# A change to a kernel

A Trainium2 kernel in raw Bass. Each change is traced through the code before it is run; then its result is given, and at the end why.

## The inputs

From the reference program:

~~~python
kernel_name = 'mk_seq_postln_d1_jaxref_r8_66d5f3'
~~~

The reference program's inputs, by name, type and shape:

~~~text
L0_attn_x: float32 [2, 2048, 128]
L0_attn_ln_gamma: float32 [128]
L0_attn_ln_beta: float32 [128]
L0_attn_in_proj_w: float32 [512, 128]
L0_attn_conv_w: float32 [256, 1, 4]
L0_attn_conv_b: float32 [256]
L0_attn_x_proj_w: float32 [96, 256]
L0_attn_dt_proj_w: float32 [256, 64]
L0_attn_dt_proj_b: float32 [256]
L0_attn_A_log: float32 [256, 16]
L0_attn_D: float32 [256]
L0_attn_out_proj_w: float32 [128, 256]
L0_ffn_Wg: float32 [128, 8]
L0_ffn_bg: float32 [8]
L0_ffn_W1: float32 [8, 128, 512]
L0_ffn_b1: float32 [8, 512]
L0_ffn_W2: float32 [8, 512, 128]
L0_ffn_b2: float32 [8, 128]
~~~

## The kernel

This version passes the check below. Parts that the changes do not touch are left out, as marked.

~~~python
from contextlib import ExitStack
import concourse.bass as bass
from concourse import mybir
ALU = mybir.AluOpType
ACT = mybir.ActivationFunctionType
BF16 = mybir.dt.bfloat16
F32 = mybir.dt.float32
U32 = mybir.dt.uint32
AX_X = mybir.AxisListType.X
P = 128
B, L, D = 2, 2048, 128
DI, N, RANK, TAPS = 256, 16, 64, 4
E, H = 8, 512
T = 512
UNITS = B * L // T
TT = T // P
HALVES = DI // P
CH = P // N
QUADS = 8
HK = H // P
NTOK = B * L
MAXT = 2 * NTOK // P + E
# ... lines 23 to 25 left out
class Unit:
    def __init__(self, i, k):
        self.i, self.k, self.b = i, k, k % 2
    def value(self, per_unit, plus):
        fixed = per_unit * self.k + plus
        if self.i is None:
            return fixed
        assert fixed > 0
        return self.i * (2 * per_unit) + fixed
    def chunk(self, plus=0):
        c = self.k // 2 + plus
        return c if self.i is None else self.i + c
    def next(self):
        return Unit(self.i, self.k + 1)
    def prev(self):
        return Unit(self.i, self.k - 1)
class Tile:
    def __init__(self, i, k):
        self.i, self.k, self.ring = i, k, k % 4
    def value(self, plus, scale=1):
        fixed = scale * (self.k + plus)
        if self.i is None:
            return fixed
        assert fixed > 0
        return self.i * (4 * scale) + fixed
# ... lines 51 to 53 left out
    def at(self, size=1):
        fixed = self.k * size
        return bass.ds(fixed if self.i is None else self.i * (4 * size) + fixed, size)
    def back(self, lag):
        return Tile(self.i, self.k - lag)
def mamba_moe(nc, consts, spare_rows, spill, row_list, results, x, ln_gamma, ln_beta, in_proj_w, conv_w, conv_b, x_proj_w, dt_proj_w, dt_proj_b,
              A_log, Dskip, out_proj_w, Wg, bg, W1, b1, W2, b2, out):
    with ExitStack() as ctx:
        def sb(name, shape, dt=F32):
            return ctx.enter_context(nc.sbuf_tensor(name, shape, dt))
        def sem(name):
            return ctx.enter_context(nc.semaphore(name))
        def after(eng, semaphore, value):
            if isinstance(value, int) and value <= 0:
                return
            eng.wait_ge(semaphore, value)
        ident = sb("ident", [P, P])
        sel = sb("sel", [96, 4, P], BF16)
        fold = sb("fold", [P, 160])
        wtapT = sb("wtapT", [P, HALVES, TAPS, P])
        wzT = sb("wzT", [P, HALVES, P])
        woutT = sb("woutT", [P, HALVES, D])
# ... lines 76 to 80 left out
        bet = sb("bet", [P, 1])
        cw = sb("cw", [P, HALVES, TAPS])
# ... lines 83 to 88 stand in the diff
        ones = sb("ones", [P, P], BF16)
        w1_sb = sb("w1_sb", [P, E, H])
        w2_sb = sb("w2_sb", [P, E, HK, D])
# ... lines 92 to 97 left out
        xin = [sb(f"xin{b}", [P, TT, D]) for b in range(B)]
        hT = [sb(f"hT{b}", [P, T + TAPS - 1]) for b in range(B)]
        uc = [sb(f"uc{b}", [P, HALVES, T]) for b in range(B)]
        sz = [sb(f"sz{b}", [P, HALVES, T]) for b in range(B)]
        Brep = [sb(f"Brep{b}", [P, T]) for b in range(B)]
        Crep = [sb(f"Crep{b}", [P, T]) for b in range(B)]
        dparts = [sb(f"dparts{b}", [96, HALVES * 4, T], BF16) for b in range(B)]
        uparts = [sb(f"uparts{b}", [96, HALVES * 4, T], BF16) for b in range(B)]
# ... lines 106 to 108 left out
        veps = sb("veps", [P, TT])
        rstd = sb("rstd", [P, TT])
        xdbl = sb("xdbl", [RANK + 2 * N, T])
        pre = sb("pre", [P, 4, T])
        t1, t2 = pre[:, 0:2, :], pre[:, 2:4, :]
# ... lines 114 to 129 left out
        yg = sb("yg", [P, HALVES, T])
# ... lines 131 to 158 left out
        tiles = sb("tiles", [P, E])
# ... lines 160 to 165 left out
        etab = sb("etab", [P, MAXT], U32)
# ... lines 167 to 187 left out
        xcomb = pre[:, 0:2, :].rearrange("p b (t d) -> p b t d", t=TT)
        total = t3[:].rearrange("p b (t d) -> p b t d", t=TT)
# ... lines 190 to 203 stand in the diff
        s_pe = sem("weights_evacuated")
        s_negA = sem("negA_done")
        s_zero = sem("dve_constants")
        s_x = [sem(f"x_loaded{b}") for b in range(B)]
        s_parts = [sem(f"parts_loaded{b}") for b in range(B)]
# ... lines 209 to 215 stand in the diff
        s_pos = sem("list_places")
        s_scat = [sem(f"rows_listed{b}") for b in range(B)]
# ... lines 218 to 239 left out
        s_fst = sem("front_stats")
        s_fag = sem("front_aggr")
        s_fve = sem("front_veps")
        s_frs = sem("front_rstd")
        s_xh = sem("xhat_done")
        s_ff = sem("front_bank_filled")
        s_fd = sem("front_bank_drained")
# ... lines 247 to 249 left out
        s_e = sem("e_done")
        s_1pe = sem("one_plus_e")
# ... lines 252 to 261 left out
        s_dr = sem("delta_rep_filled")
        s_ur = sem("du_rep_filled")
        s_ex = sem("decay_done")
        s_bu = sem("inflow_done")
        s_sc = sem("scan_done")
# ... lines 267 to 274 stand in the diff
        s_cst = sem("ln1_stats")
        s_cag = sem("ln1_aggr")
# ... lines 277 to 281 left out
        s_gex = sem("gate_exp")
        s_fs2 = sem("ln2_stats")
        s_fa2 = sem("ln2_aggr")
        s_fv2 = sem("ln2_veps")
        s_fr2 = sem("ln2_rstd")
        s_fin = sem("fin_done")
# ... lines 288 to 292 left out
        AHEAD = 12
# ... lines 294 to 303 left out
        def _(sp):
            def passed(semaphore, value):
                after(sp, semaphore, value)
# ... lines 307 to 314 stand in the diff
                    .then_inc(s_xr, 16)
            def replicate_bc(u):
                passed(s_fd, u.value(8, 6))
# ... lines 318 to 333 left out
            def spill_xn(u):
                passed(s_xn, u.value(1, 1))
                row = T * u.k if u.i is None else u.i * (2 * T) + T * u.k
# ... lines 337 to 343 stand in the diff
            sp.dma_start(cw[:], conv_w.rearrange("(h p) a k -> p h (a k)", p=P)).then_inc(s_w, 16)
            sp.dma_start(wxp_raw, x_proj_w).then_inc(s_w, 16)
# ... lines 346 to 350 left out
            for dst, src in ((cb, conv_b), (dtb, dt_proj_b), (dsk, Dskip)):
                sp.dma_start(dst[:], src.rearrange("(h p) -> p h", p=P)).then_inc(s_w, 16)
            sp.dma_start(kc[:], consts).then_inc(s_w2, 16)
# ... lines 354 to 361 stand in the diff
            for n in range(zeroed.shape[0]):
# ... lines 363 to 371 stand in the diff
                if has_next:
                    stack_parts(u.next())
# ... lines 374 to 379 left out
            sp.wait_ge(s_hc, 8 * UNITS)
            sp.wait_ge(s_st, 8 * UNITS)
            sp.dma_start(b1_rep, b1.rearrange("e h -> (e h)").partition_broadcast(P)).then_inc(s_bias, 16)
            sp.wait_ge(s_y, 8 * UNITS)
# ... lines 384 to 392 left out
            sp.wait_ge(s_lod, 2 * UNITS)
            def rows(u, plus=0):
                return bass.ds(plus + (T * u.k if u.i is None else u.i * (2 * T) + T * u.k), T)
            def load_sum(u):
# ... lines 397 to 399 left out
                if u.i is None and u.k == 0:
                    for s_ring in e_sc:
                        sp.wait_ge(s_ring, 4 * MAXT)
                for k in range(2):
                    sp.dma_start(ycomb[:, u.b, k],
                                 results[rows(u, NTOK * k), :].rearrange("(t p) d -> p t d", p=P)).then_inc(s_in, 16)
# ... lines 406 to 421 stand in the diff
            def link(ins):
                chain[0] += 1
                ins.then_inc(s_k, 1)
                pool.wait_ge(s_k, chain[0])
# ... lines 426 to 446 left out
            def power(out_, in_, ready, value, done):
                pool.wait_ge(ready, value)
                nc.gpsimd.tensor_tensor(out_, in_, minus_half[:], ALU.pow).then_inc(done, 1)
# ... lines 450 to 457 left out
            def low_delta(u):
                pool.wait_ge(s_r1, u.value(2, 1))
                pool.wait_ge(s_mid, u.value(2, 1))
                nc.gpsimd.tensor_tensor(dpart[2][:], t1[:], dpart[1][:], ALU.subtract).then_inc(s_lod, 2)
            def carry(n):
                return nc.gpsimd.tensor_tensor(carrier[:, n:n + 1], minus_half[:, 0:1], minus_half[:, 0:1], ALU.mult)
            def list_rows(u, t):
                if t == 0:
                    pool.wait_ge(s_pos, u.value(1, 1))
                    carry(8 + u.b)
                for k in range(2):
                    n = 2 * t + k
                    nc.gpsimd.indirect_dma_start(
# ... lines 471 to 488 stand in the diff
                        list_rows(u.prev(), t)
# ... lines 490 to 499 stand in the diff
                    unit(Unit(i, k), True, True)
            unit(last, True, False)
            times_c(last, 7)
# ... lines 503 to 521 left out
            def step(n, runs):
                if runs(0):
                    gather(n)
                if runs(7):
                    scatter(n.back(7))
# ... lines 527 to 537 stand in the diff
            pe.wait_ge(s_tap, 8)
            for h in range(HALVES):
                for k in range(TAPS):
# ... lines 541 to 547 left out
            nc.tensor.transpose(bank[4][:, 0:32], alog_raw, ident[0:32, 0:32]).then_inc(s_pT, 1)
            pe.wait_ge(s_pe, 7)
            pe.wait_ge(s_k, 14)
            def front_bank(u, use):
                after(pe, s_fd, u.value(8, use - 1))
                return fbanks[use % 2]
            def xhat_T(u):
                o = front_bank(u, 0)
                pe.wait_ge(s_xh, u.value(1, 1))
# ... lines 557 to 571 stand in the diff
                pe.wait_ge(s_silu, u.value(2, 2))
                for h in range(HALVES):
                    ins = nc.tensor.matmul(o[0:96, :], wxpT[:, h, :], uc[u.b][:, h, :], start=(h == 0), stop=(h == 1))
                ins.then_inc(s_ff, 1)
            def proj_dt(u, h):
# ... lines 577 to 610 stand in the diff
                for t in range(TT):
                    ins = nc.tensor.transpose(o[:, P * t:P * t + P], xn[:, t, :], ident[:])
                ins.then_inc(s_mf, 1)
            def logits(u):
# ... lines 615 to 617 left out
                ins.then_inc(s_mf, 1)
            def ranks(u):
                o = m_bank(u, "rank")
                pe.wait_ge(s_gate, u.value(GATE, 5))
                for t in range(TT + 1):
                    oo = o[:, E * t:E * t + E]
                    for s in range(t):
                        ins = nc.tensor.matmul(oo, ones[:], taken[:, s, :], start=(s == 0), stop=(t == TT and s == TT - 1))
# ... lines 626 to 654 stand in the diff
            pe.wait_ge(s_plan, 12)
            for n in range(3):
                c = min(P, LC - P * n)
                ins = nc.tensor.matmul(mbank[:, 0:MAXT], lists[0:c, n, :], pick[0:c, n, :], start=(n == 0), stop=(n == 2))
            ins.then_inc(s_pick, 1)
            def x_T(t):
# ... lines 661 to 668 stand in the diff
                                 w1_sb[:].rearrange("p e h -> p (e h)")[:, bass.ds(e * H, H)]).then_inc(e_h, 1)
            def hidden_T(t):
                pe.wait_ge(e_hb, t.value(1))
                after(pe, e_ge, t.value(-1))
                for k in range(HK):
# ... lines 674 to 681 stand in the diff
                    ins = nc.tensor.matmul(o_banks[t.ring % 2][:, 0:D], hTs[:, t.ring % 2, P * k:P * k + P],
# ... lines 683 to 697 stand in the diff
            act.wait_ge(s_pT, 1)
            for h in range(HALVES):
                nc.scalar.copy(wtapT[:, h].rearrange("p k c -> p (k c)"), bank[h][:]).then_inc(s_pe, 1)
            nc.scalar.copy(wzT[:].rearrange("p h c -> p (h c)"), bank[2][:, 0:256]).then_inc(s_pe, 1)
            nc.scalar.copy(woutT[:].rearrange("p h c -> p (h c)"), bank[2][:, 256:512]).then_inc(s_pe, 1)
# ... lines 703 to 705 left out
            def filled(u, use):
                act.wait_ge(s_ff, u.value(8, use + 1))
            def h_evac(u):
                nc.scalar.copy(hT[u.b][:, 0:TAPS - 1], hT[u.b][:, T:]).then_inc(s_carry, 1)
                act.wait_ge(s_carry, u.value(1, 1))
                filled(u, 0)
# ... lines 712 to 728 stand in the diff
                filled(u, 5)
                after(act, s_rep[1 - u.b], u.prev().chunk(1) * 256 if (u.i is not None or u.k) else 0)
                nc.scalar.copy(xdbl[:], fbanks[1][0:96, :]).then_inc(s_fd, 1)
            def dt_evac(u, h):
                filled(u, 6 + h)
                o = fbanks[h]
                nc.scalar.activation(t1[:, h, :], o[:], ACT.Abs, bias=dtb[:, h:h + 1]).then_inc(s_abs, 1)
                nc.scalar.activation(t4[:, h, :], o[:], ACT.Relu, bias=dtb[:, h:h + 1]).then_inc(s_fd, 1)
# ... lines 737 to 742 stand in the diff
            def hi_part(u, n):
                if n == 0:
                    after(act, s_parts[1 - u.b], u.prev().chunk(1) * 384 if (u.i is not None or u.k) else 0)
                act.wait_ge((s_delta, s_du)[n], u.value(1, 1))
                nc.scalar.copy((dpart, upart)[n][0][:], (t3, t4)[n][:]).then_inc(s_hi, 1)
            def mid_part(u, n):
                act.wait_ge(s_r1, u.value(2, n + 1))
                nc.scalar.copy((dpart, upart)[n][1][:], (t1, t2)[n][:]).then_inc(s_mid, 1)
            def decays(u, g):
                act.wait_ge(s_dr, u.value(32, g + 1))
                after(act, s_sc, u.value(32, g - 3))
                ch = tile_of(g // 4, g % 4)
                nc.scalar.activation(decay[:, g % 4, :], drep[g % 2][:], ACT.Exp, scale=negA[:, ch:ch + 1]).then_inc(s_ex, 1)
            def xnT_evac(u):
                act.wait_ge(s_mf, u.value(4, 2))
                nc.scalar.copy(xnT[:], mbank[:]).then_inc(s_md, 1)
# ... lines 759 to 780 stand in the diff
                for k in (1, 2):
                    unit(Unit(i, k), True, True)
# ... lines 783 to 798 left out
            act.wait_ge(s_y, 8 * UNITS)
            tile_steps(act, step)
        @block.vector
        def _(dve):
            nc.vector.memset(state[:], 0.0).then_inc(s_zero, 1)
            for b in range(B):
                nc.vector.memset(hT[b][:, T:], 0.0).then_inc(s_zero, 1)
            dve.wait_ge(s_w, 16 * 11)
            for h in range(HALVES):
                for k in range(TAPS):
# ... lines 809 to 814 stand in the diff
                    ins = nc.vector.bn_stats(st[:, t, :], src[:, t, :])
                ins.then_inc(s1, 1)
                dve.wait_ge(s1, u.value(1, 1))
                nc.vector.tensor_copy(zero2[:], zero2[:])
                for t in range(TT):
                    ins = nc.vector.bn_aggr(mvar[:, t, :], st[:, t, :])
                ins.then_inc(s2, 1)
                dve.wait_ge(s2, u.value(1, 1))
                nc.vector.tensor_scalar(ve[:], mvar[:, :, 1], eps, None, ALU.add).then_inc(s3, 1)
            def normalise(u, dst, src, mvar, rs, ready, done):
                dve.wait_ge(ready, u.value(1, 1))
                for t in range(TT):
                    ins = nc.vector.tensor_scalar(dst[:, t, :], src[:, t, :], mvar[:, t, 0:1], rs[:, t:t + 1],
                                                  ALU.subtract, ALU.mult)
                ins.then_inc(done, 1)
            def front_stats(u):
                dve.wait_ge(s_x[u.b], u.chunk(1) * 16)
                moments(u, xin[u.b], bst, mv, veps, 1e-6, s_fst, s_fag, s_fve)
# ... lines 833 to 841 stand in the diff
                dve.wait_ge(s_nc, u.value(1, 1))
                nc.vector.tensor_tensor(t3[:], t3[:], t2[:], ALU.subtract).then_inc(s_l1p, 1)
                dve.wait_ge(s_l1p, u.value(2, 1))
                nc.vector.tensor_tensor(t3[:], t3[:], t1[:], ALU.min).then_inc(s_l1p, 1)
                dve.wait_ge(s_l1p, u.value(2, 2))
                nc.vector.tensor_tensor(t3[:], t3[:], t4[:], ALU.add).then_inc(s_delta, 1)
            def delta_u(u):
                dve.wait_ge(s_delta, u.value(1, 1))
                nc.vector.tensor_tensor(t4[:], t3[:], uc[u.b][:], ALU.mult).then_inc(s_du, 1)
            def rest(u, n):
                dve.wait_ge(s_hi, u.value(2, n + 1))
                dst, src, part = ((t1, t3, dpart), (t2, t4, upart))[n]
                nc.vector.tensor_tensor(dst[:], src[:], part[0][:], ALU.subtract).then_inc(s_r1, 1)
            def low_du(u):
# ... lines 856 to 858 left out
            def inflows(u, g):
# ... lines 860 to 863 left out
                nc.vector.tensor_tensor(inflow[:, g % 2, :], urep[g % 2][:], Brep[u.b][:], ALU.mult).then_inc(s_bu, 1)
            def keep(u, q):
                dve.wait_ge(s_sc, u.value(32, 4 * q + 4))
                nc.vector.tensor_copy(state[:, u.b, q // 4, q % 4, :], hs[:, q % 2, :, T - 1]).then_inc(s_st, 1)
            def scan(u, g):
# ... lines 869 to 871 left out
                if j == 0:
                    after(dve, s_hc, u.value(8, q - 1))
                    after(dve, s_st, u.value(8, q - 1))
                nc.vector.tensor_tensor_scan(hs[:, q % 2, j, :], decay[:, j, :], inflow[:, g % 2, :],
# ... lines 876 to 885 stand in the diff
                nc.vector.scalar_tensor_tensor(res[:].rearrange("p t d -> p (t d)"),
                                               xres[:].rearrange("p t d -> p (t d)"), 2.0, mbank[:],
                                               ALU.mult, ALU.add).then_inc(s_md, 1)
# ... lines 889 to 891 left out
            def norm1(u):
                dve.wait_ge(s_spill, u.value(16, 16))
                normalise(u, xn, res, cmv, crstd, s_crs, s_xn)
            def at(u, n):
                return u.value(GATE, n)
            def gate(u):
                dve.wait_ge(s_mf, u.value(4, 3))
# ... lines 899 to 920 left out
            def place(u):
# ... lines 922 to 932 left out
                nc.vector.tensor_tensor(rank[:], counts[:, 0:TT, :], run[:].unsqueeze(1).broadcast_to([P, TT, E]),
                                        ALU.add).then_inc(s_gate, 1)
                dve.wait_ge(s_gate, at(u, 9))
                nc.vector.tensor_tensor(run[:], run[:], counts[:, TT, :], ALU.add).then_inc(s_md, 1)
# ... lines 937 to 939 left out
                dve.wait_ge(s_gate, at(u, 10))
                nc.vector.reduce_sum(posf[:].rearrange("p t k -> p (t k)"), masked[:].rearrange("p t k e -> p (t k) e"),
                                     AX_X).then_inc(s_gate, 1)
                dve.wait_ge(s_scat[u.b], u.chunk() * 128 + 16)
                nc.vector.tensor_scalar(ids[u.b][:], ids[u.b][:], 2.0 * T, None, ALU.add).then_inc(s_gate, 1)
                dve.wait_ge(s_gate, at(u, 11))
# ... lines 946 to 954 stand in the diff
                        inflows(u, 0)
# ... lines 956 to 958 left out
                        keep(u, g // 4 - 1)
# ... lines 960 to 968 stand in the diff
            nc.vector.memset(zero2[:], 0.0).then_inc(s_zero, 1)
# ... lines 970 to 979 stand in the diff
            with dve.Fori(0, (UNITS - 2) // 2) as i:
# ... lines 981 to 990 left out
            dve.wait_ge(s_md, 4 * UNITS + 1)
# ... lines 992 to 1042 left out
            def add_experts(u):
                w = 2 * TT
                here = bass.ds(w * u.k if u.i is None else u.i * (2 * w) + w * u.k, w)
                nc.vector.tensor_copy(pcur[:, u.b].rearrange("p t k -> p (t k)"), probs[:, here]).then_inc(c_p, 1)
                dve.wait_ge(c_p, u.value(1, 1))
                dve.wait_ge(c_in[u.b], u.chunk(1) * 48)
                for k in range(2):
                    for t in range(TT):
                        ins = nc.vector.scalar_tensor_tensor(
                            total[:, u.b, t, :], ycomb[:, u.b, k, t, :], pcur[:, u.b, t, k:k + 1],
# ... lines 1053 to 1070 stand in the diff
        "L0_attn_out_proj_w", "L0_ffn_Wg", "L0_ffn_bg", "L0_ffn_W1", "L0_ffn_b1", "L0_ffn_W2", "L0_ffn_b2"]
K_PARTS = [2 * TT, 2 * TT, E, NTOK // P, MAXT, 3, E, E]
# ... lines 1073 to 1100 left out
~~~

## The check

Each version is built for the chip and then run in the instruction-level simulator with its race detector on. The run must end, and the outputs must be finite and agree with the reference within bounds. A version can fail by a data race, a semaphore race, a deadlock, NaN or inf, wrong values, a read of memory that it has not written, or a refusal by the build. The simulator fills memory that was never written with NaN and refuses most reads of bytes that still belong to an earlier tile.

## Change 1, to the kernel above

~~~diff
--- before.py
+++ after.py
@@ -83,6 +83,7 @@
         cb = sb("cb", [P, HALVES])
         dtb = sb("dtb", [P, HALVES])
         dsk = sb("dsk", [P, HALVES])
+        skip = sb("skip", [P, HALVES, P])
         wg_sb = sb("wg_sb", [P, E])
         bg_rep = sb("bg_rep", [P, E])
         before = sb("before", [P, P], BF16)
@@ -190,14 +191,15 @@
         final = t4[:].rearrange("p b (t d) -> p b t d", t=TT)
         pcur = sb("pcur", [P, 2, TT, 2])
         fst = sb("fst", [P, TT, 6])
-        fmv = sb("fmv", [P, TT, 2])
-        fveps = sb("fveps", [P, TT])
-        frstd = sb("frstd", [P, TT])
+        fmv = [sb(f"fmv{b}", [P, TT, 2]) for b in range(2)]
+        fveps = [sb(f"fveps{b}", [P, TT]) for b in range(2)]
+        frstd = [sb(f"frstd{b}", [P, TT]) for b in range(2)]
         bank = [ctx.enter_context(nc.psum_tensor(f"bank{i}", [P, 512], F32)) for i in range(8)]
         drep, urep, ybank, fbanks, mbank = bank[0:2], bank[2:4], bank[4], bank[5:7], bank[7]
         xT_banks, h_banks, hT_banks, o_banks = (bank[0], bank[7]), bank[1:3], bank[3:5], bank[5:7]
         s_w = sem("weights_loaded")
-        s_w2 = sem("expert_weights_loaded")
+        s_w2 = sem("gate_weights_and_constants_loaded")
+        s_w3 = sem("expert_weights_loaded")
         s_k = sem("pool_constants")
         s_tap = sem("taps_scaled")
         s_pT = sem("weights_transposed")
@@ -209,7 +211,7 @@
         s_rep = [sem(f"bc_loaded{b}") for b in range(B)]
         s_xr = sem("xres_loaded")
         s_sp = sem("sync_steps")
-        s_out = sem("out_stored")
+        s_out = [sem(f"out_stored{b}") for b in range(B)]
         s_spill = sem("xn_spilled")
         s_list = sem("list_filled_with_spare_rows")
         s_zres = sem("results_zeroed")
@@ -267,8 +269,7 @@
         s_st = sem("state_kept")
         s_hc = sem("hc_done")
         s_y = sem("y_added")
-        s_yd = sem("y_skip_added")
-        s_yg = sem("y_gated")
+        s_yd = sem("y_gated")
         s_mf = sem("m_bank_filled")
         s_md = sem("m_bank_drained")
         s_res = sem("residual_done")
@@ -307,8 +308,8 @@
                 sp.sem_inc(s_sp, 1)
             def load_x(u):
                 passed(s_xh, u.value(1, -1))
-                sp.dma_start(xin[u.b][:], x[u.b, bass.ds(u.chunk() * T, T), :].rearrange("(t p) d -> p t d", p=P))\
-                    .then_inc(s_x[u.b], 16)
+                sp.dma_start(xin[u.b][:], x.rearrange("b l d -> (b l) d")[bass.ds(u.chunk() * T + u.b * L, T), :]
+                             .rearrange("(t p) d -> p t d", p=P)).then_inc(s_x[u.b], 16)
             def load_xres(u):
                 passed(s_res, u.value(1, 0))
                 sp.dma_start(xres[:], x[u.b, bass.ds(u.chunk() * T, T), :].rearrange("(t p) d -> p t d", p=P))\
@@ -337,7 +338,8 @@
                 sp.dma_start(spill[bass.ds(row, T), :].rearrange("(t p) d -> p t d", p=P),
                              xn[:]).then_inc(s_spill, 16)
             first, last = Unit(None, 0), Unit(None, UNITS - 1)
-            sp.dma_start(xin[0][:], x[0, 0:T, :].rearrange("(t p) d -> p t d", p=P)).then_inc(s_x[0], 16)
+            for b in range(B):
+                sp.dma_start(xin[b][:], x[b, 0:T, :].rearrange("(t p) d -> p t d", p=P)).then_inc(s_x[b], 16)
             few = nc.allow_non_contiguous_dma(reason="a few hundred elements")
             few.__enter__()
             sp.dma_start(win_raw, in_proj_w.rearrange("(c p) d -> p c d", p=P)).then_inc(s_w, 16)
@@ -354,8 +356,6 @@
             sp.dma_start(row_list.rearrange("(c p) a -> c (p a)", p=P), spare_rows).then_inc(s_list, 16)
             sp.dma_start(wg_sb[:], Wg).then_inc(s_w2, 16)
             sp.dma_start(bg_rep[:], bg.partition_broadcast(P)).then_inc(s_w2, 16)
-            sp.dma_start(w1_sb[:], W1.rearrange("e d h -> d e h")).then_inc(s_w2, 16)
-            sp.dma_start(w2_sb[:], W2.rearrange("e (k p) d -> p e k d", p=P)).then_inc(s_w2, 16)
             few.__exit__(None, None, None)
             sp.wait_ge(s_k, 1)
             zeroed = results.rearrange("(n p a) d -> n p (a d)", p=P, a=16)
@@ -363,9 +363,11 @@
                 sp.dma_start(zeroed[n], free[:, 0:16 * D]).then_inc(s_zres, 16)
             replicate_bc(first)
             stack_parts(first)
+            sp.dma_start(w1_sb[:], W1.rearrange("e d h -> d e h")).then_inc(s_w3, 16)
+            sp.dma_start(w2_sb[:], W2.rearrange("e (k p) d -> p e k d", p=P)).then_inc(s_w3, 16)
             def unit(u, has_prev, has_next):
                 if has_next:
-                    load_x(u.next())
+                    load_x(u.next().next())
                     replicate_bc(u.next())
                 if has_prev:
                     spill_xn(u.prev())
@@ -406,16 +408,17 @@
             def store(u):
                 passed(s_fin, u.value(1, 1))
                 sp.dma_start(out[u.b, bass.ds(u.chunk() * T, T), :].rearrange("(t p) d -> p t d", p=P),
-                             final[:, u.b]).then_inc(s_out, 16)
+                             final[:, u.b]).then_inc(s_out[u.b], 16)
             load_sum(Unit(None, 0))
             load_sum(Unit(None, 1))
-            store(Unit(None, 0))
             with sp.Fori(0, (UNITS - 2) // 2) as i:
                 for k in (1, 2):
                     load_sum(Unit(i, k + 1))
-                    store(Unit(i, k))
+                    store(Unit(i, k - 1))
+            store(Unit(None, UNITS - 2))
             store(Unit(None, UNITS - 1))
-            sp.wait_ge(s_out, 16 * UNITS + 16)
+            for b in range(B):
+                sp.wait_ge(s_out[b], 8 * UNITS + 16)
         @block.gpsimd
         def _(pool):
             chain = [0]
@@ -471,18 +474,18 @@
                         out=row_list, out_offset=bass.IndirectOffsetOnAxis(ap=pos[u.b][:, n:n + 1], axis=0),
                         in_=ids[u.b][:, t, k:k + 1], in_offset=None).then_inc(s_scat[u.b], 16)
             def unit(u, has_prev, has_next):
-                if has_next:
-                    power(rstd[:], veps[:], s_fve, u.value(1, 2), s_frs)
                 if has_prev:
                     times_c(u.prev(), 7)
                 for q in range(QUADS - 1):
                     if has_prev:
                         if q == 2:
                             power(crstd[:], cveps[:], s_cve, u.value(1, 0), s_crs)
-                        if q == 6:
-                            list_rows(u.prev(), 0)
-                    if q == 5 and has_next:
+                    if q == 2 and has_next:
+                        power(rstd[:], veps[:], s_fve, u.value(1, 3), s_frs)
+                    if q == 6 and has_next:
                         low_delta(u.next())
+                    if q == 6 and has_prev:
+                        list_rows(u.prev(), 0)
                     times_c(u, q)
                 if has_prev:
                     for t in range(1, TT):
@@ -490,10 +493,11 @@
             first, last = Unit(None, 0), Unit(None, UNITS - 1)
             for b in range(B):
                 nc.gpsimd.dma_start(ids[b][:].rearrange("p t k -> p (t k)"), consts[:, K_AT[b]:K_AT[b + 1]])                    .then_inc(s_scat[b], 16)
+            for n in (1, 2):
+                power(rstd[:], veps[:], s_fve, n, s_frs)
+            low_delta(first)
             pool.wait_ge(s_list, 16)
             pool.wait_ge(s_zres, 16 * (ROWS // (16 * P)))
-            power(rstd[:], veps[:], s_fve, 1, s_frs)
-            low_delta(first)
             unit(first, False, True)
             with pool.Fori(0, (UNITS - 2) // 2) as i:
                 for k in (1, 2):
@@ -527,11 +531,11 @@
             pool.wait_ge(s_spill, 16 * UNITS + 16)
             pool.wait_ge(s_y, 8 * UNITS)
             tile_steps(pool, step)
-            power(frstd[:], fveps[:], s_fv2, 1, s_fr2)
+            power(frstd[0][:], fveps[0][:], s_fv2, 1, s_fr2)
             with pool.Fori(0, (UNITS - 2) // 2) as i:
                 for k in (1, 2):
-                    power(frstd[:], fveps[:], s_fv2, Unit(i, k).value(1, 1), s_fr2)
-            power(frstd[:], fveps[:], s_fv2, UNITS, s_fr2)
+                    power(frstd[k % 2][:], fveps[k % 2][:], s_fv2, Unit(i, k).value(1, 1), s_fr2)
+            power(frstd[1][:], fveps[1][:], s_fv2, UNITS, s_fr2)
         @block.tensor
         def _(pe):
             pe.wait_ge(s_k, 3)
@@ -557,15 +561,18 @@
                 for t in range(TT):
                     ins = nc.tensor.transpose(o[:, P * t:P * t + P], xhat[:, t, :], ident[:])
                 ins.then_inc(s_ff, 1)
-            def conv_u(u, h):
-                o = front_bank(u, 1 + 2 * h)
-                pe.wait_ge(s_fd, u.value(8, 1))
-                for k in range(TAPS):
+            def conv_u(u, h, taps):
+                o = fbanks[(1 + h) % 2]
+                if 0 in taps:
+                    front_bank(u, 1 + h)
+                    pe.wait_ge(s_fd, u.value(8, 1))
+                for k in taps:
                     ins = nc.tensor.matmul(o[:], wtapT[:, h, k, :], hT[u.b][:, k:k + T],
                                            start=(k == 0), stop=(k == TAPS - 1))
-                ins.then_inc(s_ff, 1)
+                if TAPS - 1 in taps:
+                    ins.then_inc(s_ff, 1)
             def proj_z(u, h):
-                o = front_bank(u, 2 + 2 * h)
+                o = front_bank(u, 3 + h)
                 nc.tensor.matmul(o[:], wzT[:, h, :], hT[u.b][:, TAPS - 1:]).then_inc(s_ff, 1)
             def proj_x(u):
                 o = front_bank(u, 5)
@@ -577,34 +584,41 @@
                 o = front_bank(u, 6 + h)
                 pe.wait_ge(s_fd, u.value(8, 6))
                 nc.tensor.matmul(o[:], wdtT[:, h, :], xdbl[0:RANK, :]).then_inc(s_ff, 1)
-            def replicate(u, g):
-                blk, m = 4 * (g // 16) + g % 4, g // 4 % 4
+            def replicate_delta(u, g):
                 if g == 0:
                     pe.wait_ge(s_parts[u.b], u.chunk(1) * 384)
                 after(pe, s_ex, u.value(32, g - 1))
-                nc.tensor.matmul(drep[g % 2][:], sel[:, m, :], dparts[u.b][:, blk, :]).then_inc(s_dr, 1)
+                nc.tensor.matmul(drep[g % 2][:], sel[:, g // 4 % 4, :], dparts[u.b][:, 4 * (g // 16) + g % 4, :])\
+                    .then_inc(s_dr, 1)
+            def replicate_du(u, g):
                 after(pe, s_bu, u.value(32, g - 1))
-                nc.tensor.matmul(urep[g % 2][:], sel[:, m, :], uparts[u.b][:, blk, :]).then_inc(s_ur, 1)
-            def add_states(u, q):
-                pe.wait_ge(s_hc, u.value(8, q + 1))
-                if q % 4 == 0:
-                    after(pe, s_yd, u.value(2, q // 4))
+                nc.tensor.matmul(urep[g % 2][:], sel[:, g // 4 % 4, :], uparts[u.b][:, 4 * (g // 16) + g % 4, :])\
+                    .then_inc(s_ur, 1)
+            def add_states(u, q, tiles):
                 m = q % 4
-                for j in range(4):
+                if 0 in tiles:
+                    pe.wait_ge(s_hc, u.value(8, q + 1))
+                    if m == 0:
+                        after(pe, s_yd, u.value(2, q // 4))
+                        nc.tensor.matmul(ybank[:], skip[:, q // 4, :], uc[u.b][:, q // 4, :], start=True, stop=False)
+                for j in tiles:
                     ins = nc.tensor.matmul(ybank[32 * j:32 * j + 32, :], fold[:, 32 * m:32 * m + 32], hc[:, q % 2, j, :],
-                                           start=(m == 0), stop=(m == 3))
-                ins.then_inc(s_y, 1)
+                                           start=False, stop=(m == 3))
+                if 3 in tiles:
+                    ins.then_inc(s_y, 1)
             def m_bank(u, use):
                 pe.wait_ge(s_md, u.value(4, MUSES.index(use) + 1))
                 return mbank
-            def out_proj(u):
-                o = m_bank(u, "oproj")
-                pe.wait_ge(s_yg, u.value(2, 2))
-                for t in range(TT):
+            def out_proj(u, ts):
+                if 0 in ts:
+                    m_bank(u, "oproj")
+                    pe.wait_ge(s_yd, u.value(2, 2))
+                for t in ts:
                     for h in range(HALVES):
-                        ins = nc.tensor.matmul(o[:, P * t:P * t + P], yg[:, h, P * t:P * t + P], woutT[:, h, :],
+                        ins = nc.tensor.matmul(mbank[:, P * t:P * t + P], yg[:, h, P * t:P * t + P], woutT[:, h, :],
                                                start=(h == 0), stop=(h == 1))
-                ins.then_inc(s_mf, 1)
+                if TT - 1 in ts:
+                    ins.then_inc(s_mf, 1)
             def xn_T(u):
                 o = m_bank(u, "xnT")
                 pe.wait_ge(s_xn, u.value(1, 1))
@@ -626,29 +640,52 @@
                     if t < TT:
                         nc.tensor.matmul(oo, before[:], taken[:, t, :], start=(t == 0), stop=True)
                 ins.then_inc(s_mf, 1)
-            front = {3: lambda u: xhat_T(u), 4: lambda u: conv_u(u, 0), 5: lambda u: proj_z(u, 0),
-                     6: lambda u: conv_u(u, 1), 7: lambda u: proj_z(u, 1), 12: lambda u: proj_x(u),
-                     13: lambda u: proj_dt(u, 0), 14: lambda u: proj_dt(u, 1)}
-            back = {2: lambda u: add_states(u, 6), 5: lambda u: add_states(u, 7), 8: out_proj,
-                    15: xn_T, 17: logits, 20: ranks}
+            def states_at(g):
+                q, n = (g - 9) // 4, (g - 9) % 4
+                if q % 4 == 3:
+                    return q, ((0, 1), (2, 3), (), ())[n]
+                return q, (n,)
+            ahead2 = {17: xhat_T, 21: lambda u: conv_u(u, 0, (0, 1)), 22: lambda u: conv_u(u, 0, (2, 3)),
+                      23: lambda u: conv_u(u, 1, (0, 1)), 24: lambda u: conv_u(u, 1, (2, 3))}
+            front = {2: lambda u: proj_z(u, 0), 3: lambda u: proj_z(u, 1), 13: proj_x,
+                     15: lambda u: proj_dt(u, 0), 16: lambda u: proj_dt(u, 1)}
+            back = {9: lambda u: out_proj(u, (0, 1)), 10: lambda u: out_proj(u, (2, 3)),
+                    16: xn_T, 18: logits, 21: ranks}
             def unit(u, has_prev, has_next):
+                replicate_delta(u, 0)
+                replicate_delta(u, 1)
                 for g in range(4 * QUADS):
-                    replicate(u, g)
-                    if g >= 10 and g % 4 == 2:
-                        add_states(u, g // 4 - 2)
+                    replicate_du(u, g)
+                    if g + 2 < 4 * QUADS:
+                        replicate_delta(u, g + 2)
+                    if g >= 9:
+                        add_states(u, *states_at(g))
+                    elif has_prev:
+                        q, tiles = states_at(g + 32)
+                        add_states(u.prev(), q, tiles)
                     if has_next and g in front:
                         front[g](u.next())
+                    if has_next and g in ahead2:
+                        ahead2[g](u.next().next())
                     if has_prev and g in back:
                         back[g](u.prev())
             first, last = Unit(None, 0), Unit(None, UNITS - 1)
-            for g in sorted(front):
-                front[g](first)
-            pe.wait_ge(s_w2, 80)
+            for u in (first, first.next()):
+                for g in sorted(ahead2):
+                    ahead2[g](u)
+                if u is first:
+                    for g in sorted(front):
+                        front[g](u)
+            pe.wait_ge(s_w2, 48)
+            pe.wait_ge(s_negA, 1)
             unit(first, False, True)
             with pe.Fori(0, (UNITS - 2) // 2) as i:
                 for k in (1, 2):
                     unit(Unit(i, k), True, True)
             unit(last, True, False)
+            for g in range(9):
+                q, tiles = states_at(g + 32)
+                add_states(last, q, tiles)
             for g in sorted(back):
                 back[g](last)
             pe.wait_ge(s_lists, 48)
@@ -661,8 +698,7 @@
                 pe.wait_ge(e_g[t.ring], t.dmas(1))
                 after(pe, e_xe, t.value(-1))
                 nc.tensor.transpose(xT_banks[t.ring % 2][:, 0:P], xg[:, t.ring, :], ident[:]).then_inc(e_xT, 1)
-            def hidden(t):
-                e = pe.value_load(etab[0:1, t.at()], min_val=0, max_val=E - 1)
+            def hidden(t, e):
                 pe.wait_ge(e_xe, t.value(1))
                 after(pe, e_hb, t.value(-1))
                 nc.tensor.matmul(h_banks[t.ring % 2][:], xTs[:, t.ring % 2, :],
@@ -674,8 +710,7 @@
                     ins = nc.tensor.transpose(hT_banks[t.ring % 2][:, P * k:P * k + P],
                                               hbuf[:, t.ring % 2, P * k:P * k + P], ident[:])
                 ins.then_inc(e_hT, 1)
-            def output(t):
-                e = pe.value_load(etab[0:1, t.at()], min_val=0, max_val=E - 1)
+            def output(t, e):
                 pe.wait_ge(e_ge, t.value(1))
                 after(pe, e_ob, t.value(-1))
                 for k in range(HK):
@@ -683,15 +718,29 @@
                                            w2_sb[:].rearrange("p e k d -> p (e k d)")[:, bass.ds(e * (HK * D) + k * D, D)],
                                            start=(k == 0), stop=(k == HK - 1))
                 ins.then_inc(e_o, 1)
+            def expert_of(t):
+                return pe.value_load(etab[0:1, t.at()], min_val=0, max_val=E - 1)
+            known = {}
             def step(n, runs):
+                if n.i is not None and n.k == AHEAD:
+                    known.clear()
+                if n.i is None and n.k >= MAXT:
+                    known.clear()
+                if runs(4):
+                    known[n.k - 4] = expert_of(n.back(4))
+                e_h_now = known.get(n.k - 4)
+                if runs(6) and n.k - 6 not in known:
+                    known[n.k - 6] = expert_of(n.back(6))
+                e_o_now = known.get(n.k - 6)
                 if runs(3):
                     x_T(n.back(3))
                 if runs(4):
-                    hidden(n.back(4))
+                    hidden(n.back(4), e_h_now)
                 if runs(5):
                     hidden_T(n.back(5))
                 if runs(6):
-                    output(n.back(6))
+                    output(n.back(6), e_o_now)
+            pe.wait_ge(s_w3, 32)
             tile_steps(pe, step)
         @block.scalar
         def _(act):
@@ -712,17 +761,16 @@
                 nc.scalar.activation(hT[u.b][:, TAPS - 1:], fbanks[0][:], ACT.Identity, bias=bet[:], scale=gam[:])\
                     .then_inc(s_fd, 1)
             def u_evac(u, h):
-                filled(u, 1 + 2 * h)
+                filled(u, 1 + h)
                 after(act, s_lod, u.value(2, 0))
                 after(act, s_lo, u.value(2, 0))
-                nc.scalar.activation(pre[:, 2 * h, :], fbanks[1][:], ACT.Identity, bias=cb[:, h:h + 1]).then_inc(s_fd, 1)
+                nc.scalar.activation(pre[:, 2 * h, :], fbanks[(1 + h) % 2][:], ACT.Identity, bias=cb[:, h:h + 1]).then_inc(s_fd, 1)
             def z_evac(u, h):
-                filled(u, 2 + 2 * h)
-                nc.scalar.activation(pre[:, 2 * h + 1, :], fbanks[0][:], ACT.Copy).then_inc(s_fd, 1)
+                filled(u, 3 + h)
+                nc.scalar.activation(pre[:, 2 * h + 1, :], fbanks[(3 + h) % 2][:], ACT.Copy).then_inc(s_fd, 1)
             def silus(u):
                 act.wait_ge(s_fd, u.value(8, 5))
                 after(act, s_yd, u.value(2, -2))
-                after(act, s_yg, u.value(2, -2))
                 nc.scalar.activation(uc[u.b][:], pre[:, 0:4:2, :], ACT.Silu).then_inc(s_silu, 1)
                 nc.scalar.activation(sz[u.b][:], pre[:, 1:4:2, :], ACT.Silu).then_inc(s_silu, 1)
             def xdbl_evac(u):
@@ -737,6 +785,8 @@
             def exponential(u):
                 act.wait_ge(s_abs, u.value(2, 2))
                 nc.scalar.activation(t1[:], t1[:], ACT.Exp, scale=-1.0).then_inc(s_e, 1)
+                act.wait_ge(s_e, u.value(1, 1))
+                nc.scalar.activation(t2[:], t1[:], ACT.Copy, bias=1.0).then_inc(s_1pe, 1)
             def logarithm(u):
                 act.wait_ge(s_1pe, u.value(1, 1))
                 nc.scalar.activation(t3[:], t2[:], ACT.Ln).then_inc(s_ln, 1)
@@ -759,22 +809,27 @@
             def gate_exp(u):
                 act.wait_ge(s_gate, u.value(GATE, 2))
                 nc.scalar.activation(ex[:], ex[:], ACT.Exp).then_inc(s_gex, 1)
-            front = {3: h_evac, 5: lambda u: u_evac(u, 0), 6: lambda u: z_evac(u, 0), 7: lambda u: u_evac(u, 1),
-                     8: lambda u: z_evac(u, 1), 9: silus, 12: xdbl_evac, 13: lambda u: dt_evac(u, 0),
-                     14: lambda u: dt_evac(u, 1), 15: exponential, 17: logarithm, 20: lambda u: hi_part(u, 0),
-                     22: lambda u: (hi_part(u, 1), mid_part(u, 0)), 24: lambda u: mid_part(u, 1)}
-            back = {14: xnT_evac, 18: gate_exp}
+            front = {1: lambda u: u_evac(u, 0), 2: lambda u: u_evac(u, 1), 5: lambda u: z_evac(u, 0),
+                     6: lambda u: z_evac(u, 1), 11: silus, 16: xdbl_evac, 18: lambda u: dt_evac(u, 0),
+                     19: lambda u: (dt_evac(u, 1), exponential(u)), 21: logarithm, 24: lambda u: hi_part(u, 0),
+                     25: lambda u: hi_part(u, 1), 27: lambda u: mid_part(u, 0), 28: lambda u: mid_part(u, 1)}
+            ahead2 = {20: h_evac}
+            back = {18: xnT_evac, 22: gate_exp}
             def unit(u, has_prev, has_next):
                 for g in range(4 * QUADS):
                     decays(u, g)
                     if has_next and g in front:
                         front[g](u.next())
+                    if has_next and g in ahead2:
+                        ahead2[g](u.next().next())
                     if has_prev and g in back:
                         back[g](u.prev())
             first, last = Unit(None, 0), Unit(None, UNITS - 1)
             act.wait_ge(s_zero, 3)
+            h_evac(first)
             for g in sorted(front):
                 front[g](first)
+            h_evac(first.next())
             act.wait_ge(s_negA, 1)
             unit(first, False, True)
             with act.Fori(0, (UNITS - 2) // 2) as i:
@@ -809,6 +864,9 @@
                     nc.vector.tensor_scalar(wtap_raw[:, h, k, :], win_raw[:, h, :], cw[:, h, k:k + 1], None,
                                             ALU.mult).then_inc(s_tap, 1)
             dve.wait_ge(s_pe, 7)
+            dve.wait_ge(s_k, 3)
+            for h in range(HALVES):
+                nc.vector.tensor_scalar(skip[:, h, :], ident[:], dsk[:, h:h + 1], None, ALU.mult)
             nc.vector.tensor_scalar(negA[:], aexp[:], -1.0, None, ALU.mult).then_inc(s_negA, 1)
             def moments(u, src, st, mvar, ve, eps, s1, s2, s3):
                 for t in range(TT):
@@ -833,9 +891,6 @@
             def front_norm(u):
                 after(dve, s_ff, u.value(8, -7))
                 normalise(u, xhat, xin[u.b], mv, rstd, s_frs, s_xh)
-            def one_plus_e(u):
-                dve.wait_ge(s_e, u.value(1, 1))
-                nc.vector.tensor_scalar(t2[:], t1[:], 1.0, None, ALU.add).then_inc(s_1pe, 1)
             def softplus(u):
                 dve.wait_ge(s_ln, u.value(1, 1))
                 nc.vector.scalar_tensor_tensor(t2[:], t2[:], 1.0, t1[:], ALU.subtract, ALU.subtract).then_inc(s_nc, 1)
@@ -876,10 +931,7 @@
                                              state[:, u.b, q // 4, q % 4, j:j + 1], ALU.mult, ALU.add).then_inc(s_sc, 1)
             def post(u, h):
                 dve.wait_ge(s_y, u.value(8, 4 * h + 4))
-                nc.vector.scalar_tensor_tensor(yg[:, h, :], uc[u.b][:, h, :], dsk[:, h:h + 1], ybank[:],
-                                               ALU.mult, ALU.add).then_inc(s_yd, 1)
-                dve.wait_ge(s_yd, u.value(2, h + 1))
-                nc.vector.tensor_tensor(yg[:, h, :], yg[:, h, :], sz[u.b][:, h, :], ALU.mult).then_inc(s_yg, 1)
+                nc.vector.tensor_tensor(yg[:, h, :], ybank[:], sz[u.b][:, h, :], ALU.mult).then_inc(s_yd, 1)
             def residual(u):
                 dve.wait_ge(s_mf, u.value(4, 1))
                 dve.wait_ge(s_xr, u.value(16, 16))
@@ -946,9 +998,10 @@
                 nc.vector.tensor_copy(pos[u.b][:], posf[:].rearrange("p t k -> p (t k)")).then_inc(s_gate, 1)
                 dve.wait_ge(s_gate, at(u, 13))
                 dve.sem_inc(s_pos, 1)
-            front = {0: front_stats, 1: front_norm, 16: one_plus_e, 18: softplus, 21: delta_u,
-                     22: lambda u: rest(u, 0), 23: lambda u: rest(u, 1), 25: low_du}
-            back = {6: lambda u: post(u, 1), 8: residual, 13: norm1, 18: gate, 22: place}
+            front = {19: softplus, 20: delta_u,
+                     22: lambda u: rest(u, 0), 23: lambda u: rest(u, 1), 26: low_du}
+            ahead2 = {7: front_stats, 14: front_norm}
+            back = {6: lambda u: post(u, 1), 9: residual, 13: norm1, 17: gate, 21: place}
             def unit(u, has_prev, has_next):
                 for g in range(4 * QUADS):
                     if g == 0:
@@ -960,9 +1013,11 @@
                     scan(u, g)
                     if has_next and g in front:
                         front[g](u.next())
+                    if has_next and g in ahead2:
+                        ahead2[g](u.next().next())
                     if has_prev and g in back:
                         back[g](u.prev())
-                    if g == 23:
+                    if g == 22:
                         post(u, 0)
                 keep(u, QUADS - 1)
             first, last = Unit(None, 0), Unit(None, UNITS - 1)
@@ -970,10 +1025,15 @@
             dve.wait_ge(s_zero, 4)
             dve.sem_inc(s_md, 1)
             dve.sem_inc(s_spill, 16)
-            dve.sem_inc(s_out, 16)
+            for b in range(B):
+                dve.sem_inc(s_out[b], 16)
+            front_stats(first)
+            front_norm(first)
+            front_stats(first.next())
+            front_norm(first.next())
             for g in sorted(front):
                 front[g](first)
-            dve.wait_ge(s_w2, 80)
+            dve.wait_ge(s_w2, 48)
             nc.vector.tensor_copy(run[:], base).then_inc(s_zero, 1)
             dve.wait_ge(s_zero, 5)
             unit(first, False, True)
@@ -1053,18 +1113,17 @@
                             xcomb[:, u.b, t, :] if k == 0 else total[:, u.b, t, :], ALU.mult, ALU.add)
                     ins.then_inc((c_1, c_2)[k], 1)
                     dve.wait_ge((c_1, c_2)[k], u.value(1, 1))
-                moments(u, total[:, u.b], fst, fmv, fveps, 1e-5, s_fs2, s_fa2, s_fv2)
+                moments(u, total[:, u.b], fst, fmv[u.b], fveps[u.b], 1e-5, s_fs2, s_fa2, s_fv2)
             def norm2(u):
-                after(dve, s_out, u.value(16, 0))
-                normalise(u, final[:, u.b], total[:, u.b], fmv, frstd, s_fr2, s_fin)
-            for u in (Unit(None, 0), ):
-                add_experts(u)
-                norm2(u)
+                dve.wait_ge(s_out[u.b], u.chunk() * 16 + 16)
+                normalise(u, final[:, u.b], total[:, u.b], fmv[u.b], frstd[u.b], s_fr2, s_fin)
+            add_experts(Unit(None, 0))
             with dve.Fori(0, (UNITS - 2) // 2) as i:
                 for k in (1, 2):
                     add_experts(Unit(i, k))
-                    norm2(Unit(i, k))
+                    norm2(Unit(i, k - 1))
             add_experts(Unit(None, UNITS - 1))
+            norm2(Unit(None, UNITS - 2))
             norm2(Unit(None, UNITS - 1))
 _INS = ["L0_attn_x", "L0_attn_ln_gamma", "L0_attn_ln_beta", "L0_attn_in_proj_w", "L0_attn_conv_w", "L0_attn_conv_b",
         "L0_attn_x_proj_w", "L0_attn_dt_proj_w", "L0_attn_dt_proj_b", "L0_attn_A_log", "L0_attn_D",
~~~

### Trace

1. Hunks in order.
- New SBUF `skip` [128, 2, 128] fp32; `fmv`, `fveps`, `frstd` doubled; `s_w3` added; `s_out` split per b; `s_yg` removed.
- SP `load_x`: flat row `u.chunk() * T + u.b * L`; the prologue loads both `xin[b]`; W1/W2 move behind `stack_parts(first)` onto `s_w3`; `load_x(u.next().next())`; `store` lags one unit; final wait `8 * UNITS + 16` per b.
- Pool: `power(rstd…)` moves to q == 2 with `u.value(1, 3)`; `low_delta` and `list_rows` at q == 6; two prologue powers; per-b `frstd`.
- PE: front bank uses renumbered (xhat 0, conv 1–2, z 3–4, x 5, dt 6–7); `replicate` split; skip matmul opens `ybank`; `out_proj` split; new `ahead2` table for unit u+2; new prologue; expert index cache `known`.
- ACT: banks renumbered; `1 + e` joins `exponential`; `h_evac` in `ahead2`; new slots.
- DVE: `skip` built; `post` is one op on `s_yd`; `front_stats`/`front_norm` in `ahead2`; new slots; `norm2` lags one unit.

2. Counts on `s_w2`: `kc`, `wg_sb`, `bg_rep` give 48, matching `wait_ge(s_w2, 48)`; the old 80 was five DMAs, now two are on `s_w3`, waited at 32. UNITS = 2·2048/512 = 8.

3. `load_x` range. Unit 6 (i = 2, k = 2) loads Unit(i, 4): chunk 4, b 0, rows 2048..2559 of the flat 4096, in bounds. Unit 5 loads unit 7: 3·512 + 2048 = 3584..4095, in bounds. `passed(s_xh, u.value(1, -1))` for unit 2 waits for 1, the `front_norm` of unit 0, last reader of `xin[0]`. Closed.

4. PE front bank, prologue. `front_bank(u, use)` waits `s_fd >= 8k + use - 1`. For `first`: `xhat_T` use 0, no wait; `conv_u` h0 waits 0, then `s_fd >= 1`; h1 waits 1; `proj_z` waits 2 and 3; `proj_x` waits 4 and `s_silu`; `proj_dt` waits 5/6 and 6. ACT runs `h_evac(first)`, then `u_evac`, `z_evac`, `silus`, `xdbl_evac`, `dt_evac` in use order, raising `s_fd` to 8. Then `first.next()`: `xhat_T` waits `s_fd >= 7` and `s_xh >= 2`; its convs wait `s_fd >= 9`, raised by `h_evac(first.next())`, which follows the whole ACT front of `first`.

5. Does that ACT front need PE beyond this point? `hi_part` waits `s_delta`/`s_du`, `mid_part` waits `s_r1`; both come from DVE's prologue. DVE first runs `front_norm(first.next())`: `after(dve, s_ff, u.value(8, -7))` = 1, `s_frs >= 2` from the second Pool power. Then `softplus`, `delta_u`, `rest`, `low_du`. None needs PE past `proj_dt`. The prologue drains; `s_fd` = 9, `s_ff` = 11.

6. Steady state: is there a cycle between PE and ACT around `decays`? PE at step g issues `replicate_delta(u, g + 2)`, which waits `s_ex >= g + 1`, raised by ACT `decays(u, g)`. ACT `decays(g)` needs `s_dr >= g + 1`, issued at PE step g − 2. So an ACT item at slot a may depend on PE slot p only if PE step p does not need `decays(a + 1)`: p ≤ a. Also PE slot p needing ACT slot a blocks `replicate_delta(p + 3)` onward, needed by `decays(p + 3)`: a ≤ p + 2. Pairs: `z_evac` 5/6 on PE 2/3; `xdbl_evac` 16 on 13; `dt_evac` 18/19 on 15/16; `h_evac` 20 on 17; `xnT_evac` 18 on 16. Reverse: `proj_z` h0 (PE 2) needs `u_evac` h0 (ACT 1); h1 (PE 3) ACT 2; `proj_x` 13 needs `silus` 11; `proj_dt` 15 needs `s_fd >= 6`, `xdbl_evac` at 16 ≤ 17; `xhat_T` 17 needs 8k − 1, `dt_evac` h0 at 18 ≤ 19; conv 21 needs `h_evac` 20; `logits` 18 needs `xnT_evac` 18. All hold.

7. ACT against DVE. `decays(g)` waits `s_sc >= g − 3`, scan(g − 4). DVE slot d needing ACT slot a blocks scan(d + 1), needed by `decays(d + 5)`: a ≤ d + 4. `softplus` 19 on `logarithm` 21; `rest` 0 at 22 on `hi_part` 24; `rest` 1 at 23 on 25; `low_du` 26 on `mid_part` 28 (its waits are left out); `gate` 17 on `gate_exp` 22.

8. The last pair exceeds the bound: 22 > 21. `gate_exp` waits `s_gate >= GATE·k + 2`, raised inside `gate`; the body of `gate` (lines 899 to 920) is left out, so whether it waits on `s_gex` is not printed. `ranks` waits `s_gate >= 5` and the old slots were `gate` 18, `gate_exp` 18, `place` 22. If `gate` waits on `s_gex`, DVE stops in slot 17 after scan(17), `s_sc` = 32k + 18. `decays(22)` needs 32k + 19 and precedes `gate_exp`: a cycle. If `place` (slot 21) holds the wait, 22 ≤ 25 holds.

9. DVE against PE, from printed lines. PE `replicate_du(g)` waits `s_bu >= g − 1`, inflows(g − 2). `inflows` runs before `scan(u, g)`, with `inflows(u, 0)` special at g == 0, so step g issues inflows(g + 1) presumably; that line is left out. `gate` at DVE 17 waits `s_mf >= 3`, `logits` at PE 18. PE 18 needs inflows(16), done; `replicate_delta(20)` needs `decays(18)`, needing scan(14), done; `logits` needs `xnT_evac` at ACT 18, behind `dt_evac` h0, available. Closed. While DVE stands in slot 17, PE 21 needs inflows(19), not issued, so ACT `decays(23)` is unreachable too; `h_evac` 20 and `logarithm` 21 remain reachable. `place` 21 needs `ranks` (PE 21): inflows(19), `decays(21)`, fine.

10. `ybank`. The skip matmul has `start=True` over all 128 partitions and 512 columns; the Trainium skill's PSUM page states that this clears the bank's bits on the quadrants written and sets them on written columns, so the fold matmuls with `start=False` add. It waits `s_yd >= 2k + q // 4`, the previous `post`. `states_at`: q = 3 ends at g = 22, `post(u, 0)` at DVE 22 waits `s_y >= 4`; q = 4 opens at g = 25. q = 5 tiles run at 29, 30, 31 and g + 32 = 32; q = 7 at 37, 38. An empty `tiles` emits nothing. `skip` is covered by `pe.wait_ge(s_negA, 1)`, raised by the next DVE op. `uc` is rewritten only after `s_yd >= 2k − 2`.

11. `pre` aliasing: `u_evac` waits `s_lod`, `s_lo` at 2k; `t2` written by ACT after `s_abs`, behind `silus` on the same queue with a wait between. Tail: `norm2(Unit(i, 0))` waits `i·16 + 16` on `s_out[0]`; each `s_out[b]` ends at 16 + 4·16 = 80 = 8·8 + 16. `u.value(1, 1)` at k = 0 has fixed 1 > 0. `known` is cleared at loop entry; `tile_steps` is left out.

12. Weighing. The only bound broken is `gate_exp` at ACT 22 against `gate` at DVE 17, and it rests on an unprinted wait. The printed steps of `place` begin at `at(u, 9)` and are rank arithmetic, while `ex` and step 2 of `s_gate` belong to `gate`, whose old slot matched `gate_exp` exactly; that pairing points to `gate` consuming `s_gex`. The other printed counts close. The forecast is a deadlock in unit 1, with a race or a pass as the alternatives.

Verdict before the run: it deadlocks (chance of passing: 17 in 100).

### Result

The version passed the check.

## Why change 1 passed

A near version failed with a semaphore race:

~~~text
SemaphoreRace: SP (I-471) increments semaphore 117:out_stored from 128 to 144 and is not ordered after DVE (I-6861)'s wait for it >= 128, which can be met by SP (I-466) (incremented it to 128) and also by this update: on hardware the wait may pass after either.
~~~

From that version to this one (the hunks that bear on the fault; 14 others are left out):

~~~diff
--- before.py
+++ after.py
@@ -211,5 +212,5 @@
         s_xr = sem("xres_loaded")
         s_sp = sem("sync_steps")
-        s_out = sem("out_stored")
+        s_out = [sem(f"out_stored{b}") for b in range(B)]
         s_spill = sem("xn_spilled")
         s_list = sem("list_filled_with_spare_rows")
@@ -409,5 +409,5 @@
                 passed(s_fin, u.value(1, 1))
                 sp.dma_start(out[u.b, bass.ds(u.chunk() * T, T), :].rearrange("(t p) d -> p t d", p=P),
-                             final[:, u.b]).then_inc(s_out, 16)
+                             final[:, u.b]).then_inc(s_out[u.b], 16)
             load_sum(Unit(None, 0))
             load_sum(Unit(None, 1))
@@ -418,5 +418,6 @@
             store(Unit(None, UNITS - 2))
             store(Unit(None, UNITS - 1))
-            sp.wait_ge(s_out, 16 * UNITS + 32)
+            for b in range(B):
+                sp.wait_ge(s_out[b], 8 * UNITS + 16)
         @block.gpsimd
         def _(pool):
@@ -1023,5 +1026,6 @@
             dve.sem_inc(s_md, 1)
             dve.sem_inc(s_spill, 16)
-            dve.sem_inc(s_out, 32)
+            for b in range(B):
+                dve.sem_inc(s_out[b], 16)
             front_stats(first)
             front_norm(first)
@@ -1112,5 +1116,5 @@
                 moments(u, total[:, u.b], fst, fmv[u.b], fveps[u.b], 1e-5, s_fs2, s_fa2, s_fv2)
             def norm2(u):
-                dve.wait_ge(s_out, u.value(16, 16))
+                dve.wait_ge(s_out[u.b], u.chunk() * 16 + 16)
                 normalise(u, final[:, u.b], total[:, u.b], fmv[u.b], frstd[u.b], s_fr2, s_fin)
             add_experts(Unit(None, 0))
~~~

The lagged tail is where this change could most easily have broken. With `store(Unit(i, k - 1))` and `norm2(Unit(i, k - 1))`, two output DMAs can be in flight at once. In the near version both raised one `s_out`, and `norm2` waited `dve.wait_ge(s_out, u.value(16, 16))`. The wait for 128 is unit 7's (16·7 + 16). After the seed of 32, the sixth store reaches 128 and the seventh 144, so I-466 is likely unit 5's store and I-471 likely unit 6's. Unit 6's store waits only for `s_fin` from unit 6's `norm2`, not for unit 7's wait and not for unit 5's increment, so either store can meet it. Unit 7 could then overwrite `final[:, 1]` while unit 5's store still reads it (not run). The rule comes from the message. The Trainium skill's page "DMA: Bandwidth & Descriptors" agrees: two DMAs in flight on one semaphore can fill each other's count, so each in-flight buffer needs its own.

This version uses `then_inc(s_out[u.b], 16)` and `dve.wait_ge(s_out[u.b], u.chunk() * 16 + 16)`. Unit 7 waits for 64 on `s_out[1]`: seed 16 plus the stores of units 1, 3 and 5. The next increment there is unit 7's own store, held by `passed(s_fin, u.value(1, 1))` until that `norm2` ends. The earlier kernel's single `s_out` worked with unlagged stores. The pass is a simulator result; the chip was not run.

The trace in hindsight. Step 12 decided the forecast by "that pairing points to `gate` consuming `s_gex`". Step 8 had left this open, since the wait on `s_gex` is not printed, and its other branch ("22 ≤ 25 holds") showed no cycle. Step 12 turned an inference from the old equal slots into a verdict, while every printed bound in steps 4 to 7, 9 and 10 closed. Those printed lines supported a pass. The pass means the cycle does not form; where DVE waits on `s_gex` is likely later than slot 17.

Step 11 visited the real risk but only summed: 80 = 8·8 + 16 is right, yet it never asked whether a second increment could meet the wait; `passed(s_fin, u.value(1, 1))` in `store` closes that. Step 10 recounts correctly: q = 7 issues its matmuls at 37 and 38, and its tiles at 39 and 40 are empty, so nothing is emitted there. Step 6's "All hold" and the bounds of step 7 recount correctly, apart from the pair step 8 took up.

To carry over. When a change delays stores so that two DMAs can be in flight, check for each wait on their semaphore that the next increment is ordered behind that wait, as one semaphore per buffer gives here, or behind the increments that the wait counts. A suspected cycle that needs an unprinted wait should not outweigh printed counts that close.
